# A change to a kernel

A Trainium2 kernel in raw Bass. Each change is traced through the code before it is run; then its result is given, and at the end why.

## The inputs

The reference program's inputs, by name, type and shape:

~~~text
r_x_dense: float32 [512, 13]
r_x_sparse: int32 [512, 26]
L0_rec_emb_tables: float32 [26, 12500, 32]
L0_rec_lin_tables: float32 [26, 12500]
L0_rec_W0: float32 [845, 1024]
L0_rec_b0: float32 [1024]
L0_rec_W1: float32 [1024, 512]
L0_rec_b1: float32 [512]
L0_rec_W2: float32 [512, 256]
L0_rec_b2: float32 [256]
L0_rec_Wout: float32 [256, 1]
L0_rec_bout: float32 [1]
~~~

## The kernel

This version passes the check below.

~~~python
from contextlib import ExitStack
import concourse.bass as bass
from concourse import mybir
ALU = mybir.AluOpType
ACT = mybir.ActivationFunctionType
AX = mybir.AxisListType
F32 = mybir.dt.float32
I32 = mybir.dt.int32
U8 = mybir.dt.uint8
P = 128
BLOCK = 32
BANK = 512
QUADS = 6
SLICES = QUADS + 1
TAIL_SLICE = QUADS
BLOCKS = 16
RING = 4
QUARTERS = P // BLOCK
BY_ROW = ((4, 5), (4, 9), (4, 13), (4, 15))
POOL_SHARE = {(4, 5): 64}
LOADED = 32
BATCHES = len(BY_ROW) * P // LOADED
SP_ROWS = [(64, 32)] + [(unit * P + a, n) for unit in range(1, 4) for a, n in ((0, 32), (32, 32), (64, 16))]
ACT_ROWS = {0: [(96, 16)], 1: [(112, 16)]}
ACT_ROWS |= {2 + n: [(P + n // 3 * P + 80 + n % 3 * 16, 16)] for n in range(9)}
def by_gather(q, b):
    return (q, b) not in BY_ROW or (q, b) in POOL_SHARE
def slice_order(b):
    early = [q for q in range(QUADS) if (q, b) in BY_ROW]
    return [TAIL_SLICE] + early + [q for q in range(QUADS) if q not in early]
def slices_before(b):
    return 1 + sum((q, b) in BY_ROW for q in range(QUADS))
def gather_order():
    order = [(TAIL_SLICE, 0)]
    for b in range(BLOCKS):
        if b % 2 == 1 and b != BLOCKS - 1:
            order.append((TAIL_SLICE, b // 2 + 1))
        order += [(q, b) for q in range(QUADS) if by_gather(q, b)]
    return order
def deepfm(nc, table, slots, single_slots, w0, w1, w2, dense_t, columns, spreads, out):
    rows, ROW = table.shape
    D = ROW - 1
    BATCH = out.shape[0]
    EXTRA = dense_t.shape[0]
    IN, H1 = w0.shape
    H2, H3 = w2.shape
    PAIR = P // 2
    TAIL = PAIR + EXTRA
    FEATURES = (IN - EXTRA) // D
    VOCAB = rows // FEATURES
    PAIRS = BLOCKS // 2
    GATHERS = slots.shape[2]
    ROW_BYTES = 4 * ROW
    FIRST = 2 * QUADS + 2
    M1, M2, M3 = H1 // P, H2 // P, H3 // P
    assert BATCH == BLOCKS * BLOCK and D == BLOCK and QUADS * P + TAIL == IN and H3 == 2 * P
    BOUT, SEL = 0, 1
    COLUMNS = columns.shape[1]
    with ExitStack() as ctx:
        def sb(name, shape, dt=F32):
            return ctx.enter_context(nc.sbuf_tensor(name, shape, dt))
        def ps(name, shape):
            return ctx.enter_context(nc.psum_tensor(name, shape, F32))
        def sem(name):
            return ctx.enter_context(nc.semaphore(name))
        slot = sb("slot", [P, 2, GATHERS], I32)
        wrap = sb("wrap", [P, GATHERS])
        wrapped = sb("wrapped", [P, GATHERS])
        low = sb("low", [P, GATHERS])
        row_id = sb("row_id", [P, GATHERS], I32)
        single_slot = sb("single_slot", [BATCHES, 3, LOADED], I32)
        single_wrap = sb("single_wrap", [BATCHES, LOADED])
        single_wrapped = sb("single_wrapped", [BATCHES, LOADED])
        single_low = sb("single_low", [BATCHES, LOADED])
        first_byte = sb("first_byte", [BATCHES, LOADED], I32)
        quad_rows = sb("quad_rows", [P, QUADS, BLOCKS, ROW])
        pair_rows = sb("pair_rows", [P, PAIRS, ROW])
        x_t = sb("x_t", [P, SLICES, BATCH])
        w0_sb = sb("w0_sb", [P, SLICES, H1])
        w1_sb = sb("w1_sb", [P, M1, H2])
        w2_sb = sb("w2_sb", [P, M2, H3])
        col = sb("col", [P, COLUMNS])
        weight = sb("weight", [P, 1])
        warm = sb("warm", [1, 1])
        quad_squares = sb("quad_squares", [P, BLOCKS, QUADS, D])
        pair_squares = sb("pair_squares", [P, PAIRS, D])
        quad_sq = sb("quad_sq", [P, BLOCKS])
        pair_sq = sb("pair_sq", [P, PAIRS])
        quad_lin = sb("quad_lin", [P, BLOCKS])
        part = sb("part", [P, BLOCKS])
        pair_part = sb("pair_part", [P, PAIRS])
        emb_sum = sb("emb_sum", [P, BATCH])
        spread = sb("spread", [P, (H3 + H2 + H3) // QUARTERS])
        zero_row = sb("zero_row", [1, P])
        r1 = sb("r1", [P, BLOCKS, H1 // QUARTERS])
        r2 = sb("r2", [P, BLOCKS, H2 // QUARTERS])
        h1_t = sb("h1_t", [P, BLOCKS, M1, BLOCK])
        h2_t = sb("h2_t", [P, BLOCKS, M2, BLOCK])
        r3 = sb("r3", [P, BLOCKS, H3 // QUARTERS])
        dnn = sb("dnn", [P, BLOCKS])
        s_sq = sb("s_sq", [P, BATCH])
        probs = sb("probs", [1, BATCH])
        ps1 = ps("ps1", [P, M1 // 2, 2, BANK // 2])
        ps2 = ps("ps2", [P, M2 // 2, 2, BANK // 2])
        ps3 = ps("ps3", [P, M3, BANK // 2])
        ps_row = ps("ps_row", [P, BANK])
        slot_loaded = [sem(f"slot_loaded{n}") for n in range(2)]
        single_slot_loaded = sem("single_slot_loaded")
        single_step = sem("single_step")
        first_bytes_ready = sem("first_bytes_ready")
        row_landed = [sem(f"row_landed{n}") for n in range(len(BY_ROW))]
        col_loaded = sem("col_loaded")
        dense_loaded = sem("dense_loaded")
        w0_loaded = [sem(f"w0_loaded{k}") for k in range(SLICES)]
        w1_loaded = [sem(f"w1_loaded{k}") for k in range(2)]
        w2_loaded = sem("w2_loaded")
        warm_set = sem("warm_set")
        id_step = sem("id_step")
        ids_ready = sem("ids_ready")
        stored = sem("stored")
        weight_set = sem("weight_set")
        zeroed = sem("zeroed")
        zero_row_set = sem("zero_row_set")
        spread_loaded = sem("spread_loaded")
        opened = sem("opened")
        l1_biased = sem("l1_biased")
        l2_biased = sem("l2_biased")
        pair_gathered = [sem(f"pair_gathered{n}") for n in range(BLOCKS // 2)]
        gathered = [[sem(f"gathered{b}_{q}") for q in range(QUADS)] for b in range(RING)]
        x_ready = [sem(f"x_ready{b}") for b in range(BLOCKS)]
        l0_done = sem("l0_done")
        r1_ready = sem("r1_ready")
        h1_t_ready = sem("h1_t_ready")
        l1_done = sem("l1_done")
        r2_ready = sem("r2_ready")
        h2_t_ready = sem("h2_t_ready")
        l2_done = sem("l2_done")
        dnn_ready = sem("dnn_ready")
        emb_step = sem("emb_step")
        emb_ready = sem("emb_ready")
        squares_ready = sem("squares_ready")
        lin_ready = sem("lin_ready")
        pair_part_ready = sem("pair_part_ready")
        part_ready = sem("part_ready")
        part_full = sem("part_full")
        s_done = sem("s_done")
        s_sq_ready = sem("s_sq_ready")
        logit_done = sem("logit_done")
        probs_ready = sem("probs_ready")
        l0_out = [[ps1[:, 2 * n + half, 0, 0:P] for half in range(2)] for n in range(2)]
        l1_out = ps2[:, 0, 0, 0:H2 // QUARTERS]
        l2_out = ps2[:, 1, 0, 0:H3 // QUARTERS]
        out_weight = spread[:, 0:H3 // QUARTERS]
        l1_bias = spread[:, H3 // QUARTERS:(H3 + H2) // QUARTERS]
        l2_bias = spread[:, (H3 + H2) // QUARTERS:]
        s_out = ps3[0:BLOCK, 0, 0:D]
        row_out = ps_row[0:1, 0:BLOCK]
        cols = [slice(b * BLOCK, (b + 1) * BLOCK) for b in range(BLOCKS)]
        block = ctx.enter_context(nc.Block())
        table_bytes = table.rearrange("a b -> (a b)").bitcast(U8)
        def fetch_rows(queue, engine, first, count):
            batch, at = divmod(first, LOADED)
            queue.wait_ge(first_bytes_ready, 1)
            _, bytes_ = nc.values_load_multi_w_load_instructions(
                first_byte[batch:batch + 1, at:at + count], engines=[engine], min_val=0,
                max_val=(rows - 1) * ROW_BYTES,
                skip_runtime_bounds_check_because="VectorE has clamped these rows into the table")
            for single, byte in enumerate(bytes_, first):
                unit, p = divmod(single, P)
                q, b = BY_ROW[unit]
                queue.dma_start(quad_rows[p:p + 1, q, b, :].bitcast(U8),
                                table_bytes[bass.ds(byte, ROW_BYTES)].rearrange("(a b) -> a b", a=1)
                                ).then_inc(row_landed[unit], 16)
        @block.sync
        def _(sp):
            sp.dma_start(slot[:, :, 0:FIRST], slots[:, :, 0:FIRST]).then_inc(slot_loaded[0], 16)
            sp.dma_start(single_slot[:], single_slots).then_inc(single_slot_loaded, 16)
            sp.dma_start(slot[:, :, FIRST:GATHERS], slots[:, :, FIRST:GATHERS]).then_inc(slot_loaded[1], 16)
            for first, count in SP_ROWS:
                fetch_rows(sp, mybir.EngineType.SP, first, count)
            whole = out.rearrange("(a b) -> a b", a=1)
            last = (BLOCKS - 1) * BLOCK
            sp.wait_ge(probs_ready, BLOCKS - 1)
            sp.dma_start(whole[:, 0:last], probs[:, 0:last]).then_inc(stored, 16)
            sp.wait_ge(probs_ready, BLOCKS)
            sp.dma_start(whole[:, last:], probs[:, last:]).then_inc(stored, 16)
            sp.wait_ge(stored, 32)
        @block.gpsimd
        def _(pool):
            def gather(done, dst, at, some=P):
                pool.indirect_dma_start(
                    out=dst[0:some], out_offset=None, in_=table,
                    in_offset=bass.IndirectOffsetOnAxis(ap=row_id[0:some, at:at + 1], axis=0),
                ).then_inc(done, 16)
            pool.wait_ge(ids_ready, 1)
            for at, (k, b) in enumerate(gather_order()):
                if at == FIRST:
                    pool.wait_ge(ids_ready, 2)
                if k == TAIL_SLICE:
                    gather(pair_gathered[b], pair_rows[:, b, :], at)
                else:
                    if k == 0 and b >= RING:
                        pool.wait_ge(x_ready[b - RING], SLICES)
                    gather(gathered[b % RING][k], quad_rows[:, k, b, :], at, POOL_SHARE.get((k, b), P))
        @block.vector
        def _(dve):
            nc.vector.memset(warm[:], 0.0).then_inc(warm_set, 1)
            nc.vector.memset(weight[:], 0.5).then_inc(weight_set, 1)
            nc.vector.memset(zero_row[:], 0.0).then_inc(zero_row_set, 1)
            def row_ids(piece, some):
                raw, row0 = slot[:, 0, some], slot[:, 1, some]
                dve.wait_ge(slot_loaded[piece], 16)
                nc.vector.tensor_scalar(wrap[:, some], raw, 0.0, float(VOCAB), ALU.is_lt, ALU.mult
                                        ).then_inc(id_step, 1)
                nc.vector.scalar_tensor_tensor(low[:, some], raw, float(VOCAB - 1), row0, ALU.min, ALU.add
                                               ).then_inc(id_step, 1)
                dve.wait_ge(id_step, 3 * piece + 2)
                nc.vector.tensor_tensor(wrapped[:, some], wrap[:, some], low[:, some], ALU.add
                                        ).then_inc(id_step, 1)
                dve.wait_ge(id_step, 3 * piece + 3)
                nc.vector.tensor_tensor(row_id[:, some], wrapped[:, some], row0, ALU.max).then_inc(ids_ready, 1)
            row_ids(0, slice(0, FIRST))
            raw, row0, byte0 = (single_slot[:, n, :] for n in range(3))
            dve.wait_ge(single_slot_loaded, 16)
            nc.vector.tensor_scalar(single_wrap[:], raw, 0.0, float(VOCAB), ALU.is_lt, ALU.mult).then_inc(single_step, 1)
            nc.vector.scalar_tensor_tensor(single_low[:], raw, float(VOCAB - 1), row0, ALU.min, ALU.add
                                           ).then_inc(single_step, 1)
            dve.wait_ge(single_step, 2)
            nc.vector.tensor_tensor(single_wrapped[:], single_wrap[:], single_low[:], ALU.add).then_inc(single_step, 1)
            dve.wait_ge(single_step, 3)
            nc.vector.scalar_tensor_tensor(first_byte[:], single_wrapped[:], float(ROW_BYTES), byte0, ALU.mult, ALU.max
                                           ).then_inc(first_bytes_ready, 1)
            row_ids(1, slice(FIRST, GATHERS))
            nc.vector.memset(s_sq[:], 0.0).then_inc(zeroed, 1)
            def turn_quads(n, places):
                for i in places:
                    q = slice_order(n)[i]
                    if (q, n) in BY_ROW:
                        dve.wait_ge(row_landed[BY_ROW.index((q, n))], (P - POOL_SHARE.get((q, n), 0)) * 16)
                    if by_gather(q, n):
                        before = sum(by_gather(q, b) for b in range(n % RING, n, RING))
                        dve.wait_ge(gathered[n % RING][q], before * 16 + 16)
                    nc.vector.transpose(x_t[:, q, cols[n]], quad_rows[:, q, n, 0:D]
                                        ).then_inc(x_ready[n], 1)
            def sum_block(n):
                dve.wait_ge(x_ready[n], SLICES)
                nc.vector.tensor_reduce(emb_sum[:, cols[n]],
                                        x_t[:, 0:QUADS, cols[n]].rearrange("p q b -> p b q"),
                                        AX.X, ALU.add).then_inc(emb_step, 1)
                nc.vector.tensor_reduce(quad_lin[:, n:n + 1], quad_rows[:, :, n:n + 1, D].rearrange("p q n -> p n q"),
                                        AX.X, ALU.add).then_inc(lin_ready, 1)
                dve.wait_ge(emb_step, n + 1)
                nc.vector.tensor_tensor(emb_sum[0:PAIR, cols[n]], emb_sum[0:PAIR, cols[n]],
                                        x_t[0:PAIR, TAIL_SLICE, cols[n]], ALU.add).then_inc(emb_ready, 1)
            def finish_part(n):
                half, pair = n % 2, n // 2
                rows_ = slice(half * PAIR, (half + 1) * PAIR)
                dve.wait_ge(lin_ready, n + 1)
                dve.wait_ge(squares_ready, n + 1)
                nc.vector.scalar_tensor_tensor(part[:, n:n + 1], quad_sq[:, n:n + 1], -0.5, quad_lin[:, n:n + 1],
                                               ALU.mult, ALU.add).then_inc(part_ready, 1)
                if half == 0:
                    nc.vector.scalar_tensor_tensor(pair_part[:, pair:pair + 1], pair_sq[:, pair:pair + 1], -0.5,
                                                   pair_rows[:, pair, D:D + 1], ALU.mult, ALU.add
                                                   ).then_inc(pair_part_ready, 1)
                dve.wait_ge(part_ready, n + 1)
                dve.wait_ge(pair_part_ready, n // 2 + 1)
                nc.vector.tensor_tensor(part[rows_, n:n + 1], part[rows_, n:n + 1], pair_part[rows_, pair:pair + 1],
                                        ALU.add).then_inc(part_full, 1)
            def turn_pair(n):
                dve.wait_ge(pair_gathered[n // 2], 16)
                for h in range(2):
                    nc.vector.transpose(x_t[0:PAIR, TAIL_SLICE, cols[n + h]],
                                        pair_rows[h * PAIR:(h + 1) * PAIR, n // 2, 0:D]
                                        ).then_inc(x_ready[n + h], 1)
            turn_pair(0)
            turn_quads(0, range(1, SLICES))
            dve.wait_ge(spread_loaded, 16)
            dve.wait_ge(opened, 2)
            nc.vector.tensor_copy(l1_out, l1_bias).then_inc(l1_biased, 1)
            nc.vector.tensor_copy(l2_out, l2_bias).then_inc(l2_biased, 1)
            for n in range(BLOCKS):
                more = n + 1 < BLOCKS
                for part_ in range(2):
                    dve.wait_ge(l0_done, 2 * n + part_ + 1)
                    nc.vector.tensor_scalar(r1[:, n, part_ * P:(part_ + 1) * P], l0_out[n % 2][part_], 0.0, None,
                                            ALU.max).then_inc(r1_ready, 1)
                    dve.wait_ge(r1_ready, 2 * n + part_ + 1)
                    nc.vector.transpose(h1_t[:, n, part_ * M1 // 2:(part_ + 1) * M1 // 2, :],
                                        r1[:, n, part_ * P:(part_ + 1) * P].rearrange("p (c i) -> p c i", i=BLOCK)
                                        ).then_inc(h1_t_ready, 1)
                if n > 0:
                    dve.wait_ge(dnn_ready, n)
                    nc.vector.tensor_copy(l2_out, l2_bias).then_inc(l2_biased, 1)
                    finish_part(n - 1)
                if more:
                    early = slices_before(n + 1)
                    if n % 2 == 0 and n + 2 < BLOCKS:
                        turn_pair(n + 2)
                    turn_quads(n + 1, range(1, early + 1))
                sum_block(n)
                if more:
                    turn_quads(n + 1, [early + 1])
                dve.wait_ge(l1_done, n + 1)
                nc.vector.tensor_scalar(r2[:, n, :], l1_out, 0.0, None, ALU.max).then_inc(r2_ready, 1)
                dve.wait_ge(r2_ready, n + 1)
                nc.vector.transpose(h2_t[:, n], r2[:, n, :].rearrange("p (c i) -> p c i", i=BLOCK)
                                    ).then_inc(h2_t_ready, 1)
                if more:
                    nc.vector.tensor_copy(l1_out, l1_bias).then_inc(l1_biased, 1)
                    turn_quads(n + 1, [early + 2])
                else:
                    finish_part(n)
                dve.wait_ge(l2_done, n + 1)
                nc.vector.scalar_tensor_tensor(r3[:, n, :], l2_out, 0.0, out_weight, ALU.max, ALU.mult,
                                               accum_out=dnn[:, n:n + 1]).then_inc(dnn_ready, 1)
                if more:
                    turn_quads(n + 1, range(early + 3, SLICES))
        @block.tensor
        def _(pe):
            def quarter(weights, j):
                return weights.rearrange("p (c j i) -> p j c i", j=QUARTERS, i=BLOCK)[:, j]
            def in_quarter(ps_, j):
                return ps_[j * BLOCK:(j + 1) * BLOCK, :].rearrange("p (c i) -> p c i", i=BLOCK)
            def l0_slices(n, places):
                for i in places:
                    k = slice_order(n)[i]
                    rows_ = TAIL if k == TAIL_SLICE else P
                    if n == 0:
                        pe.wait_ge(w0_loaded[k], 16)
                    pe.wait_ge(x_ready[n], i + 1)
                    for half in range(2):
                        some = slice(half * M1 // 2, (half + 1) * M1 // 2)
                        for j in range(QUARTERS):
                            mm = nc.tensor.matmul(in_quarter(l0_out[n % 2][half], j), x_t[0:rows_, k, cols[n]],
                                                  quarter(w0_sb[0:rows_, k, :], j)[:, some],
                                                  start=(i == 0), stop=(i == SLICES - 1), skip_group_check=True)
                        if i == SLICES - 1:
                            mm.then_inc(l0_done, 1)
            def open_sums():
                pe.wait_ge(zero_row_set, 1)
                for out_ in (l1_out, l2_out):
                    width = out_.shape[1]
                    for j in range(QUARTERS):
                        mm = nc.tensor.matmul(out_[j * BLOCK:(j + 1) * BLOCK, :], zero_row[:, 0:BLOCK],
                                              zero_row[:, 0:width], start=True, stop=False, skip_group_check=True)
                    mm.then_inc(opened, 1)
            def l1_all(n):
                pe.wait_ge(l1_biased, n + 1)
                for c in range(M1):
                    if c % (M1 // 2) == 0:
                        if n == 0:
                            pe.wait_ge(w1_loaded[c // (M1 // 2)], 16)
                        pe.wait_ge(h1_t_ready, 2 * n + c // (M1 // 2) + 1)
                    for j in range(QUARTERS):
                        mm = nc.tensor.matmul(in_quarter(l1_out, j), h1_t[:, n, c, :],
                                              quarter(w1_sb[:, c, :], j), start=False, stop=(c == M1 - 1),
                                              skip_group_check=True)
                mm.then_inc(l1_done, 1)
            def l2_all(n):
                pe.wait_ge(l2_biased, n + 1)
                if n == 0:
                    pe.wait_ge(w2_loaded, 16)
                pe.wait_ge(h2_t_ready, n + 1)
                for c in range(M2):
                    for j in range(QUARTERS):
                        mm = nc.tensor.matmul(in_quarter(l2_out, j), h2_t[:, n, c, :],
                                              quarter(w2_sb[:, c, :], j), start=False, stop=(c == M2 - 1),
                                              skip_group_check=True)
                mm.then_inc(l2_done, 1)
            def sum_features(n):
                pe.wait_ge(emb_ready, n + 1)
                nc.tensor.matmul(s_out, col[:, SEL:SEL + BLOCK], emb_sum[:, cols[n]], start=True, stop=True
                                 ).then_inc(s_done, 1)
            def logits(n):
                if n > 0:
                    pe.wait_ge(probs_ready, n)
                pe.wait_ge(part_full, n + 1)
                nc.tensor.matmul(row_out, part[:, n:n + 1], col[:, SEL:SEL + BLOCK],
                                 start=True, stop=False, skip_group_check=True)
                pe.wait_ge(s_sq_ready, n + 1)
                nc.tensor.matmul(row_out, weight[:], s_sq[:, cols[n]], start=False, stop=False,
                                 skip_group_check=True)
                pe.wait_ge(dnn_ready, n + 1)
                nc.tensor.matmul(row_out, dnn[:, n:n + 1], col[:, SEL:SEL + BLOCK],
                                 start=False, stop=True, skip_group_check=True).then_inc(logit_done, 1)
            open_sums()
            pe.wait_ge(dense_loaded, 16)
            pe.wait_ge(col_loaded, 16)
            pe.wait_ge(weight_set, 1)
            l0_slices(0, range(SLICES))
            for n in range(BLOCKS):
                more = n + 1 < BLOCKS
                early = slices_before(n + 1)
                if more:
                    l0_slices(n + 1, range(early))
                l1_all(n)
                if more:
                    l0_slices(n + 1, range(early, early + 2))
                if n > 0:
                    logits(n - 1)
                sum_features(n)
                l2_all(n)
                if more:
                    l0_slices(n + 1, range(early + 2, SLICES))
            logits(BLOCKS - 1)
        @block.scalar
        def _(act):
            act.wait_ge(slot_loaded[0], 16)
            act.dma_start(x_t[PAIR:TAIL, TAIL_SLICE, :], dense_t).then_inc(dense_loaded, 16)
            act.dma_start(w0_sb[0:TAIL, TAIL_SLICE, :], w0[QUADS * P:IN, :]).then_inc(w0_loaded[TAIL_SLICE], 16)
            act.dma_start(col[:], columns).then_inc(col_loaded, 16)
            for k in range(QUADS):
                act.dma_start(w0_sb[:, k, :], w0[k * P:k * P + P, :]).then_inc(w0_loaded[k], 16)
            act.dma_start(spread[:], spreads).then_inc(spread_loaded, 16)
            w1_rows = w1.rearrange("(m p) n -> p m n", p=P)
            half = M1 // 2
            for n in range(2):
                act.dma_start(w1_sb[:, n * half:(n + 1) * half, :], w1_rows[:, n * half:(n + 1) * half, :]
                              ).then_inc(w1_loaded[n], 16)
            act.dma_start(w2_sb[:], w2.rearrange("(m p) n -> p m n", p=P)).then_inc(w2_loaded, 16)
            def sigmoid(n):
                act.wait_ge(logit_done, n + 1)
                nc.scalar.activation(probs[:, cols[n]], row_out, ACT.Sigmoid,
                                     bias=col[0:1, BOUT:BOUT + 1]).then_inc(probs_ready, 1)
            act.wait_ge(warm_set, 1)
            nc.scalar.activation(warm[:], warm[:], ACT.Sigmoid)
            act.wait_ge(col_loaded, 16)
            for n in range(BLOCKS):
                act.wait_ge(x_ready[n], SLICES)
                if n % 2 == 0:
                    nc.scalar.activation(pair_squares[:, n // 2, :], pair_rows[:, n // 2, 0:D], ACT.Square,
                                         accum_out=pair_sq[:, n // 2:n // 2 + 1])
                nc.scalar.activation(quad_squares[:, n], quad_rows[:, :, n, 0:D], ACT.Square,
                                     accum_out=quad_sq[:, n:n + 1]).then_inc(squares_ready, 1)
                if n == 0:
                    for first, count in ACT_ROWS.get(n, []):
                        fetch_rows(act, mybir.EngineType.Activation, first, count)
                    act.wait_ge(zeroed, 1)
                else:
                    sigmoid(n - 1)
                act.wait_ge(s_done, n + 1)
                nc.scalar.activation(s_sq[0:BLOCK, cols[n]], s_out, ACT.Square).then_inc(s_sq_ready, 1)
                for first, count in ACT_ROWS.get(n, []) if n > 0 else []:
                    fetch_rows(act, mybir.EngineType.Activation, first, count)
            sigmoid(BLOCKS - 1)
def kernel(r_x_dense, r_x_sparse, L0_rec_emb_tables, L0_rec_lin_tables, L0_rec_W0, L0_rec_b0,
           L0_rec_W1, L0_rec_b1, L0_rec_W2, L0_rec_b2, L0_rec_Wout, L0_rec_bout):
    import numpy as np
    import concourse.bacc as bacc
    from concourse.bass_utils import run_bass_kernel_spmd
    emb, lin = np.asarray(L0_rec_emb_tables), np.asarray(L0_rec_lin_tables)
    features, vocab, d = emb.shape
    batch = r_x_sparse.shape[0]
    per_quad = P // BLOCK
    blocks = batch // BLOCK
    table = np.concatenate([emb, lin[:, :, None]], axis=2).reshape(features * vocab, d + 1)
    def gather_slots(x):
        x = x.reshape(blocks, BLOCK, features).transpose(0, 2, 1)
        columns = []
        for k, b in gather_order():
            if k == TAIL_SLICE:
                columns.append(x[2 * b:2 * b + 2, QUADS * per_quad:, :].reshape(P))
            else:
                columns.append(x[b, k * per_quad:(k + 1) * per_quad, :].reshape(P))
        return np.stack(columns, axis=1)
    first_row = np.broadcast_to(np.arange(0, features * vocab, vocab, dtype=np.int32), (batch, features))
    slots = np.stack([gather_slots(np.asarray(r_x_sparse)), gather_slots(first_row)], axis=1)
    def by_row(x):
        x = x.reshape(blocks, BLOCK, features).transpose(0, 2, 1)
        return np.concatenate([x[b, q * per_quad:(q + 1) * per_quad, :].reshape(P) for q, b in BY_ROW])
    row_bytes = 4 * (d + 1)
    single_slots = np.stack([by_row(np.asarray(r_x_sparse)).reshape(BATCHES, LOADED),
                             by_row(first_row).reshape(BATCHES, LOADED),
                             by_row(first_row * np.int32(row_bytes)).reshape(BATCHES, LOADED)], axis=1)
    def spread(x):
        return np.repeat(np.asarray(x).reshape(-1, per_quad, BLOCK).transpose(1, 0, 2).reshape(per_quad, -1), BLOCK, axis=0)
    bout = np.broadcast_to(np.asarray(L0_rec_bout).reshape(1, 1), (P, 1))
    sel = np.tile(np.eye(BLOCK, dtype=np.float32), (per_quad, per_quad))
    columns = np.concatenate([bout, sel], axis=1)
    dense = np.asarray(r_x_dense)
    arrays = {
        "table": table, "slots": slots, "single_slots": single_slots,
        "w0": np.concatenate([np.asarray(L0_rec_W0), np.asarray(L0_rec_b0)[None, :]], axis=0),
        "w1": np.asarray(L0_rec_W1), "w2": np.asarray(L0_rec_W2),
        "dense_t": np.concatenate([dense.T, np.ones((1, batch), dense.dtype)], axis=0), "columns": columns,
        "spreads": np.concatenate([spread(L0_rec_Wout), spread(L0_rec_b1), spread(L0_rec_b2)], axis=1),
    }
    arrays = {k: np.ascontiguousarray(a) for k, a in arrays.items()}
    nc = bacc.Bacc("TRN2", target_bir_lowering=False, num_devices=1)
    args = [nc.dram_tensor(k, a.shape, mybir.dt.from_np(a.dtype), kind="ExternalInput").ap()
            for k, a in arrays.items()]
    out = nc.dram_tensor("out", (batch,), F32, kind="ExternalOutput").ap()
    deepfm(nc, *args, out)
    r = run_bass_kernel_spmd(nc, [arrays], core_ids=[0])
    return r.results[0]["out"]
~~~

## The check

Each version is built for the chip and then run in the instruction-level simulator with its race detector on. The run must end, and the outputs must be finite and agree with the reference within bounds. A version can fail by a data race, a semaphore race, a deadlock, NaN or inf, wrong values, a read of memory that it has not written, or a refusal by the build. The simulator fills memory that was never written with NaN and refuses most reads of bytes that still belong to an earlier tile.

## Change 1, to the kernel above

~~~diff
--- before.py
+++ after.py
@@ -29,13 +29,13 @@
     early = [q for q in range(QUADS) if (q, b) in BY_ROW]
     return [TAIL_SLICE] + early + [q for q in range(QUADS) if q not in early]
 def slices_before(b):
-    return 1 + sum((q, b) in BY_ROW for q in range(QUADS))
+    return 1 + sum(not by_gather(q, b) for q in range(QUADS))
 def gather_order():
     order = [(TAIL_SLICE, 0)]
     for b in range(BLOCKS):
         if b % 2 == 1 and b != BLOCKS - 1:
             order.append((TAIL_SLICE, b // 2 + 1))
-        order += [(q, b) for q in range(QUADS) if by_gather(q, b)]
+        order += [(q, b) for q in slice_order(b)[1:] if by_gather(q, b)]
     return order
 def deepfm(nc, table, slots, single_slots, w0, w1, w2, dense_t, columns, spreads, out):
     rows, ROW = table.shape
@@ -199,7 +199,7 @@
                 if k == TAIL_SLICE:
                     gather(pair_gathered[b], pair_rows[:, b, :], at)
                 else:
-                    if k == 0 and b >= RING:
+                    if k == slice_order(b)[1] and b >= RING:
                         pool.wait_ge(x_ready[b - RING], SLICES)
                     gather(gathered[b % RING][k], quad_rows[:, k, b, :], at, POOL_SHARE.get((k, b), P))
         @block.vector
~~~

### Trace

1. The diff, in order.
 - `slices_before(b)` counts slices that are not by gather. It feeds `early` on VectorE and TensorE.
 - `gather_order()` takes each block's gathers in `slice_order(b)[1:]`. It touches columns of `row_id`, the host's `slots`, and the issue order on Pool.
 - Pool's ring guard changes from `k == 0` to `k == slice_order(b)[1]`. It touches `x_ready` waits and `gathered[b % RING][k]`.

2. `slices_before` by hand. `(4, 5)` is in `POOL_SHARE`, so `by_gather(4, 5)` is true and block 5 drops from 2 to 1. Blocks 9, 13 and 15 stay at 2, and all others stay at 1. For n=4, VectorE turns place 1, then 2, then 3, then `range(4, 7)`, so six places are covered once. TensorE takes `range(1)`, `range(1, 3)`, `range(3, 7)`, which is seven places.

3. Can the new split for block 5 deadlock? TensorE's place 0 needs `x_ready[5]` ≥ 1, the tail, turned by `turn_pair(4)` in iteration 2. `l1_all(4)` follows. Places 1 and 2 need `x_ready[5]` ≥ 3, and VectorE turns both before its `l1_done` wait of 5. VectorE's place 3 follows that wait, and TensorE asks for it only after `l2_all(4)`, whose `h2_t_ready` VectorE has produced earlier. This is the shape every early=1 block has, and no cycle is found.

4. Gather order. Block 0 gives tail plus q 0..5, entries 0..6. Block 1 gives tail 1 and q 0..5, entries 7..13, so `FIRST` = 14 still falls at block 2. Block 5 becomes 4,0,1,2,3,5. Blocks 9, 13 and 15 have `slice_order` 4,0,1,2,3,5 after the tail, with 4 filtered out, leaving 0,1,2,3,5. The total is unchanged, and the host builds `slots` from the same function, so `at` still matches its rows.

5. The 64-row share for (4, 5): `gather(..., POOL_SHARE.get((k, b), P))` writes partitions 0..63. Rows 64..127 come from SP (64, 32) and ACT (96, 16) and (112, 16), which gives 64 × 16 on `row_landed[0]`, as VectorE waits. ACT issues its last 16 at n=1, long before block 5. Closed.

6. Guard by hand. At b=4, `slice_order(4)[1]` is 0, so Pool waits on `x_ready[0]` ≥ 7. At b=5 it is 4, the first gather of that block, so Pool waits on `x_ready[1]`. At b=8 it is 0 and Pool waits on `x_ready[4]`. At b=9 `slice_order(9)[1]` is 4, but (4, 9) is not gathered. The loop never sees k=4 for b=9, so the wait on `x_ready[5]` never issues. The same holds at b=13 (`x_ready[9]` lost) and b=15 (`x_ready[11]` lost).

7. What did the lost wait protect? `quad_rows[:, k, b, :]` has its own place for each b, so no bytes are reused. The semaphore is reused: blocks 1, 5, 9 and 13 all increment `gathered[1][k]`. VectorE for block 5, q=0, waits for `before * 16 + 16` = 32, meant to be block 1 plus block 5.

8. Does another wait order block 9's gathers behind that one? The last Pool wait before them is `x_ready[4]` ≥ 7 at b=8. VectorE finishes block 4's places at the end of iteration 3, while most of block 5's waits come in iteration 4. So `x_ready[4]` does not show block 5's `gathered[1][0]` wait as passed. Pool issue order does not help: the Trainium skill's DMA page says that a DMA's engines finish independently, that DMAs through one engine are not ordered by completion, and that two DMAs in flight on one semaphore can satisfy a wait early.

9. Hence `gathered[1][0]` at 16 can climb to 32 from a mixture of block 5's and block 9's increments. VectorE could then transpose block 5 rows that have not landed. The same mixture occurs for q = 1, 2, 3, 5, for block 13 against 9 (only `x_ready[8]` held), and for block 15 against 11 (only `x_ready[10]` held).

10. Weighing: the early split, gather columns and shares hold. The missing order between increments of one semaphore and the wait is structural, present whatever the timing. Stale or NaN rows in `quad_rows` would need unlucky timing. The forecast is a semaphore race on `gathered`, first for block 9 against block 5.

Verdict before the run: it fails with a semaphore race (chance of passing: 4 in 100).

### Result

The version failed with a semaphore race.

~~~text
SemaphoreRace: DVE (I-1446) waits for semaphore $146 gathered1_0 >= 32, which can be met by Pool (I-1009) (incremented it to 32) and also by Pool (I-1087) (incremented it to 48): on hardware the wait may pass after either.
~~~

## Trying a fix

Step 6 found it, with steps 7 to 9. The DVE wait `gathered1_0` >= 32 is block 5's; the increments to 32 and 48 are likely blocks 5 and 9. The guard must fire at each block's first issued gather, which also mends blocks 13 and 15.

~~~diff
--- before.py
+++ after.py
@@ -200,5 +200,5 @@
                     gather(pair_gathered[b], pair_rows[:, b, :], at)
                 else:
-                    if k == slice_order(b)[1] and b >= RING:
+                    if b >= RING and k == next(q for q in slice_order(b)[1:] if by_gather(q, b)):
                         pool.wait_ge(x_ready[b - RING], SLICES)
                     gather(gathered[b % RING][k], quad_rows[:, k, b, :], at, POOL_SHARE.get((k, b), P))
~~~

The guard now picks q=0 for blocks 9, 13 and 15 and keeps q=4 for block 5, so every block from 4 on waits for `x_ready[b - RING]` >= 7 before any `gathered` increment. VectorE's earlier waits are then behind it. The restored waits need only gathers of blocks up to b-4, pairs already issued and single rows, so a deadlock is unlikely. The split for block 5 remains the smaller risk. Chance of passing: 95 in 100.

The patched version passed the check.

The run confirms that the wait on `x_ready[b - RING]`, issued before the first quad gather of each block from 4 on, ends the race; the patched version was not run on a chip. The patch cures the fault: 9, 13 and 15 get their wait back, and block 5's stays at q=4. The rest of the change stays, and one line serves all blocks.

## Why change 1 failed

An increment that a wait for a count does not include is safe when it is ordered after that wait, or after the increments that the wait counts. In the first kernel `k == 0` was gathered in every block, so that guard ran for every block from 4 on and gave the order. In change 1 it never ran for block 9, so block 9's increment to 48 was ordered after neither block 5's wait for 32 nor the increments that this wait counted.

The Trainium skill's DMA page gives the ground: with two DMAs in flight on one semaphore, the later one's early engine completions can fill the count before the earlier one has landed. On a chip block 5 could be transposed from rows not yet landed; not run.

The trace in hindsight. The forecast of the failure was right. Step 6 decided it, and steps 7 and 8 carried it to the shared semaphore; the message's increment to 48 is a value that the trace did not write out. One phrase is too wide: step 7 says that blocks 1, 5, 9 and 13 all increment `gathered[1][k]`, but for k = 4 blocks 9 and 13 do not, since their slice 4 comes by row. The message shows one pair; 13 against 9 and 15 against 11 are not in it. The patched version keeps the new gather order and `slices_before`, and its pass supports steps 2 to 5 in the simulator.

To carry over. When a once-per-block wait is keyed to a particular loop item, check for every block that the item really occurs in the list being iterated, especially where another function filters that list and the wait keeps increments of a reused DMA semaphore apart.
